# Quantised context projection, grouped-query attention and mixture-of-experts transformer layer

A Trainium2 kernel in raw Bass, and a series of changes to it. Each change is traced through the code, then its result is given.

The kernel runs four stages: a block-quantised projection of normalised tokens against a context, attention over 4 key-value groups with 4 query heads each, a router, and 8 experts. In each stage every engine has its own instruction stream, and counting semaphores order the streams; `FREE` gives some counts a starting credit. Attention works through group and batch pairs numbered `it`, and `FILL` places the next pair's projections, norms and transposes between the score, softmax and value steps of the current one. In attention, fp32 operands are split into a high part, written by the scalar engine, and a low part, written by the vector or pool engine, and products use the three pairs in `SPLITS`. Eight PSUM banks are shared: 0 and 1 for projections and outputs, 3 and 4 for scores, 5 and 6 for probability transposes, 7 for values, while `TR` names the banks of the query and key transposes.

## The inputs

The reference program's inputs, by name, type and shape:

~~~text
x: float32 [4, 512, 512]
ctx_2048: float32 [4, 512, 512]
L0_ffn_attn_norm_w: float32 [512]
L0_ffn_q_w: float32 [2048, 512]
L0_ffn_k_w: float32 [512, 512]
L0_ffn_v_w: float32 [512, 512]
L0_ffn_o_w: float32 [512, 2048]
L0_ffn_q_norm_w: float32 [128]
L0_ffn_k_norm_w: float32 [128]
L0_ffn_ffn_norm_w: float32 [512]
L0_ffn_gate_w: float32 [8, 512]
L0_ffn_wg: float32 [8, 352, 512]
L0_ffn_wu: float32 [8, 352, 512]
L0_ffn_wd: float32 [8, 512, 352]
~~~

## The kernel

This version passes the check below. Parts that the changes do not touch are left out, as marked.

~~~python
import concourse.bass as bass
from concourse import mybir
from contextlib import ExitStack
F32 = mybir.dt.float32
F32R = mybir.dt.float32r
BF16 = mybir.dt.bfloat16
U32 = mybir.dt.uint32
I32 = mybir.dt.int32
ALU = mybir.AluOpType
ACT = mybir.ActivationFunctionType
AX = mybir.AxisListType
B, S, D = 4, 512, 512
P = 128
NT = B * S // P
TT = S // P
KC = D // P
HD = 128
HQ, HKV = 16, 4
G = HQ // HKV
E, I = 8, 352
IC = -(-I // P)
IP = IC * P
FP8_MAX = 448.0
RSQRT_MAGIC = float(0x5F3759DF)
EXPONENT_BITS = 0x7F800000
FP8_LEAST_NORMAL = 2.0 ** -6
FP8_ROUND = 1.5 * 2.0 ** 20
SPLITS = ((0, 0), (0, 1), (1, 0))
class Steps:
    def __init__(self, engine, sem, base=0):
        self.engine, self.sem, self.base, self.n = engine, sem, base, 0
    def done(self, ins):
        self.n += 1
        ins.then_inc(self.sem, 1)
    def wait(self):
        self.engine.wait_ge(self.sem, self.base + self.n)
    def chain(self, ins):
        self.done(ins)
        self.wait()
def wait_apart(engine, passed, sem, value):
    engine.wait_ge(sem, value)
    engine.sem_inc(passed, 1)
def rsqrt(nc, chain, out, x, t, u):
    chain(nc.vector.tensor_scalar(u.bitcast(U32), x.bitcast(U32), 1, None, ALU.logical_shift_right))
    chain(nc.vector.tensor_scalar(out.bitcast(I32), u.bitcast(I32), -1.0, RSQRT_MAGIC, ALU.mult, ALU.add))
    for _ in range(3):
        chain(nc.vector.tensor_tensor(t, out, out, ALU.mult))
        chain(nc.vector.scalar_tensor_tensor(u, t, -0.5, x, ALU.mult, ALU.mult))
        chain(nc.vector.scalar_tensor_tensor(out, u, 1.5, out, ALU.add, ALU.mult))
def build(nc, x, ctxT, w_attn, wqkvo, qn, kn, cos, sin, w_ffn, gateT, wexp, ident_d, mask_d, ranklow_d, out):
    ctx = ExitStack()
    with ctx:
        acc = ctx.enter_context(nc.sbuf_tensor("acc", [P, NT, D], F32))
        ident = ctx.enter_context(nc.sbuf_tensor("ident", [P, P], F32))
        identb = ctx.enter_context(nc.sbuf_tensor("identb", [P, P], BF16))
        x1_dram = nc.dram_tensor("x1_scratch", (P, NT, D), F32, kind="Internal").ap()
        hT_dram = nc.dram_tensor("hT_scratch", (B, P, 2 * KC * S), F32, kind="Internal").ap()
        quant_projection(nc, x, ctxT, w_attn, ident_d, acc, ident, identb, x1_dram, hT_dram)
        attention(nc, wqkvo, qn, kn, cos, sin, mask_d, acc, ident, identb, hT_dram)
        with ExitStack() as moe:
            tokT = [moe.enter_context(nc.sbuf_tensor(f"tokT_{n}", [P, KC, B * S], F32R)) for n in ("hi", "lo")]
            combine = moe.enter_context(nc.sbuf_tensor("combine", [P, NT, E], F32))
            router(nc, w_ffn, gateT, ranklow_d, acc, ident, tokT, combine, x1_dram)
            experts(nc, wexp, acc, tokT, combine, out)
def quant_projection(nc, x, ctxT, w_attn, ident_d, acc, ident, identb, x1_dram, hT_dram):
    with ExitStack() as ctx:
        def sb(name, shape, dt=F32):
            return ctx.enter_context(nc.sbuf_tensor(name, shape, dt))
        def sem(name):
            return ctx.enter_context(nc.semaphore(name))
# ... lines 71 to 97 left out
        part = [ctx.enter_context(nc.psum_tensor(f"part{i}", [P, S], F32)) for i in range(KC)]
        trq = [ctx.enter_context(nc.psum_tensor(f"trq{i}", [P, KC, P], BF16)) for i in range(2)]
        trh = [ctx.enter_context(nc.psum_tensor(f"trh{i}", [P, S], F32)) for i in range(2)]
# ... lines 101 to 111 left out
        def _(sp):
# ... lines 113 to 117 left out
            with sp.Fori(0, B) as b:
                sp.wait_ge(x1_ready, b + 1)
                sp.dma_start(x1_dram[:, bass.ds(b * TT, TT), :], xs[:, bass.ds(b * TT, TT), :]).then_inc(x1_saved, 16)
                sp.wait_ge(lo_ready, TT * (b + 1))
                for i in range(2):
                    sp.dma_start(hT_dram[bass.ds(b, 1), :, i * KC * S:(i + 1) * KC * S].rearrange("b p n -> (b p) n"),
                                 hT[i][:, :, :].rearrange("p c n -> p (c n)").bitcast(F32)).then_inc(hT_saved, 16)
            sp.wait_ge(x1_saved, 16 * B)
            sp.wait_ge(hT_saved, 32 * B)
        @block.scalar
        def _(act):
# ... lines 129 to 132 left out
            with act.Fori(0, B) as b:
# ... lines 134 to 139 left out
                for t in range(TT):
                    act.wait_ge(trq_done, TT * b + t + 1)
                    nc.scalar.activation(xqT[:, t, :, :], trq[t % 2][:, :, :], ACT.Copy).then_inc(xqT_ready, 1)
                act.wait_ge(hT_saved, 32 * b)
                for t in range(TT):
# ... lines 145 to 150 left out
        def _(pool):
            pool.wait_ge(ctx_colmax, 1)
            nc.gpsimd.partition_all_reduce(camaxall[:, :], camax[:, :], P, bass.bass_isa.ReduceOp.max).then_inc(ctx_max, 1)
            with pool.Fori(0, B) as b:
                pool.wait_ge(ctx_magic, b + 1)
                nc.gpsimd.tensor_tensor(cv[:, :], cv[:, :], cm[:, :], ALU.add).then_inc(pool_step, 1)
                pool.wait_ge(pool_step, (TT + 1) * b + 1)
                nc.gpsimd.tensor_tensor(cq[:, :, :].rearrange("p c n -> p (c n)"), cv[:, :], cm[:, :], ALU.subtract).then_inc(ctx_quant, 1)
                for t in range(TT):
                    pool.wait_ge(magic_ready, TT * b + t + 1)
                    nc.gpsimd.tensor_tensor(v[:, t, :], v[:, t, :], m[:, t, :], ALU.add).then_inc(pool_step, 1)
                    pool.wait_ge(pool_step, (TT + 1) * b + t + 2)
                    nc.gpsimd.tensor_tensor(xq[:, t, :], v[:, t, :], m[:, t, :], ALU.subtract).then_inc(xq_ready, 1)
        @block.tensor
        def _(pe):
            pe.wait_ge(identb_ready, 1)
            with pe.Fori(0, B) as b:
                for t in range(TT):
                    pe.wait_ge(xq_ready, TT * b + t + 1)
                    if t >= 2:
                        pe.wait_ge(xqT_ready, TT * b + t - 1)
                    for k in range(KC):
                        last = nc.tensor.transpose(trq[t % 2][:, k, :], xq[:, t, k * P:(k + 1) * P], identb[:, :])
                    last.then_inc(trq_done, 1)
                pe.wait_ge(ctx_quant, b + 1)
                for t in range(TT):
                    pe.wait_ge(xqT_ready, TT * b + t + 1)
                    for k in range(KC):
                        if t:
                            pe.wait_ge(part_used, TT * KC * b + KC * (t - 1) + k + 1)
                        nc.tensor.matmul(part[k][:, :], xqT[:, t, k, :], cq[:, k, :], start=True, stop=True).then_inc(part_done, 1)
                for t in range(TT):
                    pe.wait_ge(hn_ready, TT * b + t + 1)
                    if t >= 2:
                        pe.wait_ge(lo_ready, TT * b + t - 1)
                    for k in range(KC):
                        last = nc.tensor.transpose(trh[t % 2][:, k * P:(k + 1) * P], hn[:, t, k * P:(k + 1) * P], ident[:, :])
                    last.then_inc(trh_done, 1)
        @block.vector
        def _(dve):
            pre = Steps(dve, dve_step)
            for b in range(B):
                dve.wait_ge(ctx_in[b], 16)
                last = nc.vector.tensor_reduce(camax[:, b * 16:(b + 1) * 16],
                                               cs[:, b * KC:(b + 1) * KC, :].rearrange("p c (n k) -> p (c n) k", k=P),
                                               AX.X, ALU.max, apply_absolute_value=True)
            last.then_inc(ctx_colmax, 1)
            dve.wait_ge(ctx_max, 1)
# ... lines 199 to 206 left out
            with dve.Fori(0, B) as b:
                own = Steps(dve, dve_step, pre.n + b * per_batch)
                def moments(tile):
                    for t in range(TT):
                        own.done(nc.vector.bn_stats(stats[:, t, :], tile(t)))
                    wait_apart(dve, passed, dve_step, own.base + own.n)
                    for t in range(TT):
                        own.done(nc.vector.bn_aggr(mv[:, t, :], stats[:, t, :]))
                    own.wait()
                moments(lambda t: xs[:, bass.ds(b * TT + t, 1), :].rearrange("p a d -> p (a d)"))
                own.chain(nc.vector.tensor_scalar(var[:, :], mv[:, :, 1], 1e-5, None, ALU.add))
                rsqrt(nc, own.chain, rstd[:, :], var[:, :], t1[:, :], t2[:, :])
                for t in range(TT):
                    own.chain(nc.vector.tensor_scalar(xhat[:, t, :], xs[:, bass.ds(b * TT + t, 1), :].rearrange("p a d -> p (a d)"),
                                                      mv[:, t, 0:1], rstd[:, t:t + 1], ALU.subtract, ALU.mult))
                own.chain(nc.vector.tensor_reduce(amax[:, :], xhat[:, :, :].rearrange("p t (k d) -> p (t k) d", d=P), AX.X, ALU.max,
                                                  apply_absolute_value=True))
                own.chain(nc.vector.tensor_scalar(amax[:, :], amax[:, :], 1e-4, None, ALU.max))
                own.chain(nc.vector.reciprocal(ainv[:, :], amax[:, :]))
                nc.vector.tensor_scalar(ainv[:, :], ainv[:, :], FP8_MAX, None, ALU.mult).then_inc(xhat_ready, 1)
                cblock = cs[:, bass.ds(b * KC, KC), :].rearrange("p c (n k) -> p (c n) k", k=P)
                own.chain(nc.vector.tensor_tensor(cv[:, :].rearrange("p (a k) -> p a k", k=P), cblock,
                                                  cinv[:, bass.ds(b * 16, 16)].unsqueeze(2).broadcast_to([P, 16, P]), ALU.mult))
                own.chain(nc.vector.tensor_scalar(cm[:, :].bitcast(U32), cv[:, :].bitcast(U32), EXPONENT_BITS, None, ALU.bitwise_and))
                nc.vector.tensor_scalar(cm[:, :], cm[:, :], FP8_LEAST_NORMAL, FP8_ROUND, ALU.max, ALU.mult).then_inc(ctx_magic, 1)
                own.chain(nc.vector.tensor_scalar(ascale[:, :], amax[:, :], 1.0 / FP8_MAX, None, ALU.mult))
                for t in range(TT):
                    own.done(nc.vector.tensor_tensor(comb[:, t, :, :], cscale[:, bass.ds(b * 16, 16)].rearrange("p (k n) -> p k n", n=4),
                                                     ascale[:, t * KC:(t + 1) * KC].unsqueeze(2).broadcast_to([P, KC, 4]), ALU.mult))
                for t in range(TT):
# ... lines 237 to 239 left out
                for t in range(TT):
                    for k in range(KC):
                        dve.wait_ge(part_done, TT * KC * b + KC * t + k + 1)
                        if k:
                            dve.wait_ge(part_used, TT * KC * b + KC * t + k)
                        for n in range(4):
                            x1 = xs[:, bass.ds(b * TT + t, 1), n * P:(n + 1) * P].rearrange("p a d -> p (a d)")
                            last = nc.vector.scalar_tensor_tensor(x1, part[k][:, n * P:(n + 1) * P], comb[:, t, k, n:n + 1], x1,
                                                                  ALU.mult, ALU.add)
                        last.then_inc(part_used, 1)
                wait_apart(dve, passed, part_used, TT * KC * (b + 1))
                moments(lambda t: xs[:, bass.ds(b * TT + t, 1), :].rearrange("p a d -> p (a d)"))
                own.chain(nc.vector.tensor_scalar(var[:, :], mv[:, :, 1], 1e-5, None, ALU.add))
                rsqrt(nc, own.chain, rstd[:, :], var[:, :], t1[:, :], t2[:, :])
                for t in range(TT):
                    own.done(nc.vector.tensor_scalar(acc[:, bass.ds(b * TT + t, 1), :].rearrange("p a d -> p (a d)"),
                                                     xs[:, bass.ds(b * TT + t, 1), :].rearrange("p a d -> p (a d)"),
                                                     mv[:, t, 0:1], rstd[:, t:t + 1], ALU.subtract, ALU.mult))
                own.chain(nc.vector.tensor_tensor(t1[:, :], rstd[:, :], rstd[:, :], ALU.mult))
# ... lines 259 to 262 left out
                for t in range(TT):
                    nc.vector.tensor_scalar(hn[:, t, :], acc[:, bass.ds(b * TT + t, 1), :].rearrange("p a d -> p (a d)"),
                                            rstd[:, t:t + 1], None, ALU.mult).then_inc(hn_ready, 1)
                for t in range(TT):
                    dve.wait_ge(hi_ready, TT * b + t + 1)
                    for k in range(KC):
                        last = nc.vector.scalar_tensor_tensor(hT[1][:, k, t * P:(t + 1) * P], trh[t % 2][:, k * P:(k + 1) * P],
                                                              wcol[:, k:k + 1], hT[0][:, k, t * P:(t + 1) * P].bitcast(F32),
                                                              ALU.mult, ALU.subtract)
                    last.then_inc(lo_ready, 1)
                assert own.n == per_batch, own.n
LOOP1_STEPS = 75
FILL = {(0, 1): [("u", 4)], (0, 2): [("q", 0)], (0, 3): [("kv", 0), ("q", 1)],
        (1, 1): [("kv", 1)], (1, 2): [("q", 2)], (1, 3): [("kv", 2)],
        (2, 1): [("q", 3)], (2, 2): [("kv", 3)], (2, 3): [("n", 0), ("o", 0)],
        (3, 1): [("o", 1)], (3, 2): [("m", 0), ("o", 2)], (3, 3): [("t", 0), ("t", 1), ("t", 2), ("o", 3), ("t", 3)]}
def attention(nc, wqkvo, qn, kn, cos, sin, mask_d, acc, ident, identb, hT_dram):
    with ExitStack() as ctx:
        def sb(name, shape, dt=F32):
            return ctx.enter_context(nc.sbuf_tensor(name, shape, dt))
        def sem(name):
            return ctx.enter_context(nc.semaphore(name))
        CH = 512
        NCH, RING, QKV = 10, 5, 6
        R = G * HD + HD
        KEYS = [(q + 1) * P for q in range(TT)]
        P_AT = [sum(KEYS[:q]) for q in range(TT)]
        QS = [S - j * P for j in range(TT)]
        PT_AT = [sum(QS[:j]) for j in range(TT)]
        hT = sb("hTb", [P, 2, KC, S], F32R)
        stage = [sb(f"stage{i}", [P, CH]) for i in range(RING)]
# ... lines 294 to 298 left out
        kT = [[sb(f"kT{i}_{n}", [P, S], F32R) for n in ("hi", "lo")] for i in range(2)]
        v = [[sb(f"v{i}_{n}", [P, TT, HD], F32R) for n in ("hi", "lo")] for i in range(2)]
        prob = [sb(f"prob{i}", [P, sum(KEYS)]) for i in range(2)]
        pT = [sb(f"pT_{n}", [P, sum(QS)], F32R) for n in ("hi", "lo")]
        aT = [[sb(f"aT{i}_{n}", [P, G, S], F32R) for n in ("hi", "lo")] for i in range(2)]
        mask = sb("mask", [P, P], BF16)
        ssum = sb("ssum", [P, TT, G + 1])
        rn = sb("rn", [P, TT, G + 1])
        n1, n2, n15 = (sb(n, [P, TT * (G + 1)]) for n in ("n1", "n2", "n15"))
        scale = [sb(f"scale{i}", [P, TT, G]) for i in range(2)]
        nscale = [sb(f"nscale{i}", [P, TT, G]) for i in range(2)]
        top, bias = sb("top", [P, G * TT]), sb("bias", [P, G * TT])
        total, rtotal = sb("total", [P, G * TT]), sb("rtotal", [P, G * TT])
        bank = [ctx.enter_context(nc.psum_tensor(f"bank{i}", [P, S], F32)) for i in range(8)]
        SC, PT, PV = 3, 5, 7
        TR = (2, PT, PT + 1, 2, 2)
        const_in, ht_in, mask_ready = sem("const_in2"), sem("ht_in"), sem("mask_ready")
        stage_in = [sem(f"stage_in{i}") for i in range(RING)]
        w_hi, w_split = sem("w_hi"), sem("w_split")
        projq, projkv = sem("projq"), sem("projkv")
        q_squared, kv_squared = sem("q_squared"), sem("kv_squared")
        q_rotated, kv_rotated, rope_added, k_ready = sem("q_rotated"), sem("kv_rotated"), sem("rope_added"), sem("k_ready")
        qk_tr, qk_hi, qk_lo = sem("qk_tr"), sem("qk_hi"), sem("qk_lo")
        scored, biased, exp_done, inverted = sem("scored"), sem("biased"), sem("exp_done"), sem("inverted")
        prob_ready, prob3_ready, norm_seed, norm_done, pool_own = (sem(n) for n in ("prob_ready", "prob3_ready", "norm_seed", "norm_done", "pool_own"))
        pt_tr, pt_hi, pt_lo, pv_step = sem("pt_tr"), sem("pt_hi"), sem("pt_lo"), sem("pv_step")
        at_hi, at_lo, o_done, o_added = sem("at_hi"), sem("at_lo"), sem("o_done"), sem("o_added")
        dve_own = sem("dve_own")
        FREE = {exp_done: 2, pt_lo: 2, pv_step: 4, at_lo: 1, o_added: 8, o_done: 5, projkv: 1, projq: 1, q_rotated: 1,
                q_squared: 1, kv_rotated: 1, kv_squared: 1, rope_added: 2, qk_lo: 1}
        block = ctx.enter_context(nc.Block())
        def wq(i, k):
            return w[i][:, k * CH:(k + 1) * CH]
        def wkv(i, k):
            return w[i][:, G * CH + k * 2 * HD:G * CH + (k + 1) * 2 * HD]
        def wo(i, h):
            return w[i][:, (QKV + h) * CH:(QKV + h + 1) * CH]
        def batches(engine, attend):
            attend(0, 0, True, False)
            with engine.Fori(0, HKV - 1) as g:
                for b in range(1, B):
                    attend(g, b, False, False)
                attend(g + 1, 0, False, False)
            for b in range(1, B):
                attend(HKV - 1, b, False, b == B - 1)
        def fill(h, place, handlers, first, last):
            for kind, i in FILL.get((h, place), ()):
                if kind in handlers and not (first and kind == "o") and not (last and kind not in "ou"):
                    handlers[kind](i)
        @block.sync
        def _(sp):
            def load(g, c, slot):
                src = wqkvo[g, c, :, :] if isinstance(g, int) else wqkvo[bass.ds(g, 1), c, :, :].rearrange("g p n -> (g p) n")
                sp.dma_start(stage[slot][:, :], src).then_inc(stage_in[slot], 16)
            def load_group(g, chunks):
                for i in chunks:
                    sp.wait_ge(w_split, NCH * g + QKV + i - RING + 1)
                    load(g if i < NCH - QKV else g + 1, (QKV + i) % NCH, (QKV + i) % RING)
# ... lines 357 to 369 left out
        def _(pool):
            def add_rope(j, t):
                pool.wait_ge(kv_rotated, FREE[kv_rotated] + TT * j + t + 1)
                nc.gpsimd.tensor_tensor(r[:, t, :], r[:, t, :], rot[t % 2][:, :], ALU.add).then_inc(rope_added, 1)
            def split_lo(s, c):
                pool.wait_ge(w_hi, s + 1)
                sl = slice(c * CH, (c + 1) * CH)
                nc.gpsimd.tensor_tensor(w[1][:, sl], stage[c % RING][:, :], w[0][:, sl].bitcast(F32),
                                        ALU.subtract).then_inc(w_split, 1)
# ... lines 379 to 390 left out
            def normalise(it, h, q):
                pool.wait_ge(inverted, 16 * it + 4 * h + q + 1)
                p = prob[h % 2][:, P_AT[q]:P_AT[q] + KEYS[q]]
                nc.gpsimd.tensor_tensor(p, p, rtotal[:, 4 * h + q:4 * h + q + 1].broadcast_to([P, KEYS[q]]), ALU.mult).then_inc(prob_ready, 1)
            def attend(g, b, first, last):
                it = 4 * g + b
                work = {"kv": lambda t: add_rope(it + 1, t), "n": lambda _: newton(it + 1)}
                for h in range(G):
                    normalise(it, h, 0)
                    normalise(it, h, 1)
                    fill(h, 1, work, first, last)
                    normalise(it, h, 2)
                    fill(h, 2, work, first, last)
                    fill(h, 3, work, first, last)
                if b == 0:
                    for c in range(QKV, NCH):
                        split_lo(NCH * g + c, c)
                if b == 2 and not (isinstance(g, int) and g == HKV - 1):
                    for c in range(QKV):
                        split_lo(NCH * (g + 1) + c, c)
# ... lines 411 to 417 left out
            batches(pool, attend)
        @block.tensor
        def _(pe):
            def project(g, b, t, kv):
# ... lines 422 to 426 left out
                if kv:
                    pe.wait_ge(kv_rotated, FREE[kv_rotated] + TT * j + t)
                else:
                    pe.wait_ge(q_rotated, FREE[q_rotated] + TT * j + t)
                if t == 0:
                    pe.wait_ge(o_added, TT * j)
                o = bank[1][:, 0:2 * HD] if kv else bank[0][:, :]
                for k in range(KC):
                    for n, (a, c) in enumerate(SPLITS):
                        last = nc.tensor.matmul(o, hT[:, a, k, t * P:(t + 1) * P], wkv(c, k) if kv else wq(c, k),
                                                start=(k == 0 and n == 0), stop=(k == KC - 1 and n == 2))
                last.then_inc(projkv if kv else projq, 1)
            def transpose_qk(j, i):
                if i == 0:
                    pe.wait_ge(k_ready, j + 1)
                if i in (0, 3, 4):
                    pe.wait_ge(qk_lo, FREE[qk_lo] + (G + 1) * j + {0: 0, 3: 1, 4: 4}[i])
                at = G * HD if i == 0 else (i - 1) * HD
                for t in range(TT):
                    last = nc.tensor.transpose(bank[TR[i]][:, t * P:(t + 1) * P], r[:, t, at:at + HD], ident[:, :])
                last.then_inc(qk_tr, 1)
            def score(it, b, h, q):
                if q == 0:
                    pe.wait_ge(qk_lo, FREE[qk_lo] + (G + 1) * it + h + 2)
                pe.wait_ge(exp_done, FREE[exp_done] + 16 * it + 4 * h + q - 1)
                o = bank[SC + q % 2]
                for n, (a, c) in enumerate(SPLITS):
                    nc.tensor.matmul(o[:, 0:KEYS[q]], qT[a][:, h, q * P:(q + 1) * P], kT[b % 2][c][:, 0:KEYS[q]], start=(n == 0), stop=False)
                nc.tensor.matmul(o[:, q * P:(q + 1) * P], identb[:, :], mask[:, :], start=False, stop=True).then_inc(scored, 1)
            def transpose_p(s, h, j):
                if j == 0:
                    pe.wait_ge(prob_ready, 3 * s + 3)
                    pe.wait_ge(prob3_ready, s + 1)
                pe.wait_ge(pt_lo, FREE[pt_lo] + 4 * s + j - 1)
                for q in range(j, TT):
                    last = nc.tensor.transpose(bank[PT + j % 2][:, (q - j) * P:(q - j + 1) * P],
                                               prob[h % 2][:, P_AT[q] + j * P:P_AT[q] + (j + 1) * P], ident[:, :])
                last.then_inc(pt_tr, 1)
            def values(s, b, h, j):
                if h == 0 and j == 0:
                    pe.wait_ge(kv_rotated, FREE[kv_rotated] + s + TT)
                if j == 0:
                    pe.wait_ge(at_lo, FREE[at_lo] + s)
                pe.wait_ge(pt_lo, FREE[pt_lo] + 4 * s + j + 1)
                for n, (a, c) in enumerate(SPLITS):
                    last = nc.tensor.matmul(bank[PV][:, j * P:S], v[b % 2][a][:, j, :], pT[c][:, PT_AT[j]:PT_AT[j] + QS[j]],
                                            start=(j == 0 and n == 0), stop=(j == TT - 1 and n == 2))
                last.then_inc(pv_step, 1)
            def output(g, b, t, projected):
# ... lines 476 to 484 left out
                for h in range(G):
                    for n, (a, c) in enumerate(SPLITS):
                        last = nc.tensor.matmul(bank[t % 2][:, :], aT[b % 2][a][:, h, t * P:(t + 1) * P], wo(c, h),
                                                start=(h == 0 and n == 0), stop=(h == G - 1 and n == 2))
                last.then_inc(o_done, 1)
            def attend(g, b, first, last):
                it = 4 * g + b
                gn, bn = (g, b + 1) if b < B - 1 else (g + 1, 0)
                gp, bp = (g, b - 1) if b else (g - 1, B - 1)
                work = {"q": lambda t: project(gn, bn, t, False), "kv": lambda t: project(gn, bn, t, True),
                        "o": lambda t: output(gp, bp, t, not last), "t": lambda i: transpose_qk(it + 1, i),
                        "u": lambda i: transpose_qk(it, i)}
                for h in range(G):
                    s, hp = G * it + h - 1, (h - 1) % G
                    bv = b if h else b - 1
                    before = not (first and h == 0)
                    score(it, b, h, 0)
                    score(it, b, h, 1)
                    fill(h, 1, work, first, last)
                    if before:
                        transpose_p(s, hp, 0)
                        transpose_p(s, hp, 1)
                    score(it, b, h, 2)
                    fill(h, 2, work, first, last)
                    if before:
                        values(s, bv, hp, 0)
                        transpose_p(s, hp, 2)
                        values(s, bv, hp, 1)
                        transpose_p(s, hp, 3)
                    score(it, b, h, 3)
                    if before:
                        values(s, bv, hp, 2)
                        values(s, bv, hp, 3)
                    fill(h, 3, work, first, last)
            pe.sem_inc(projkv, FREE[projkv])
            pe.sem_inc(projq, FREE[projq])
# ... lines 521 to 523 left out
            for t in range(TT):
                project(0, 0, t, False)
                project(0, 0, t, True)
            for i in range(G):
                transpose_qk(0, i)
# ... lines 529 to 538 left out
        def _(act):
            def load_hT(j, bn):
                act.dma_start(hT[:, :, :, :].rearrange("p a k n -> p (a k n)").bitcast(F32), hT_dram[bn]).then_inc(ht_in, 16)
            def split_hi(s, c, nth):
                act.wait_ge(stage_in[c % RING], 16 * nth)
                nc.scalar.activation(w[0][:, c * CH:(c + 1) * CH], stage[c % RING][:, :], ACT.Copy).then_inc(w_hi, 1)
            def square_q(j, t):
                act.wait_ge(projq, FREE[projq] + TT * j + t + 1)
                act.wait_ge(rope_added, FREE[rope_added] + TT * j + t - 1)
                for h in range(G):
                    last = nc.scalar.activation(rot[t % 2][:, h * HD:(h + 1) * HD], bank[0][:, h * HD:(h + 1) * HD], ACT.Square,
                                                accum_out=ssum[:, t, h:h + 1])
                last.then_inc(q_squared, 1)
            def square_kv(j, b, t, more):
                act.wait_ge(projkv, FREE[projkv] + TT * j + t + 1)
                nc.scalar.activation(v[b % 2][0][:, t, :], bank[1][:, HD:2 * HD], ACT.Copy)
                nc.scalar.activation(rot[t % 2][:, G * HD:R], bank[1][:, 0:HD], ACT.Square, accum_out=ssum[:, t, G:G + 1]).then_inc(kv_squared, 1)
                if t == TT - 1 and more:
                    load_hT(j + 1, (b + 1) % B)
            def exponentials(it, b, h, q):
                act.wait_ge(biased, 16 * it + 4 * h + q + 1)
                nc.scalar.activation(prob[h % 2][:, P_AT[q]:P_AT[q] + KEYS[q]], bank[SC + q % 2][:, 0:KEYS[q]], ACT.Exp,
                                     bias=bias[:, 4 * h + q:4 * h + q + 1], scale=scale[b % 2][:, q, h:h + 1],
                                     accum_out=total[:, 4 * h + q:4 * h + q + 1]).then_inc(exp_done, 1)
            def hi_p(s, j):
                act.wait_ge(pt_tr, 4 * s + j + 1)
                act.wait_ge(pv_step, FREE[pv_step] + 4 * s + j - 3)
                nc.scalar.activation(pT[0][:, PT_AT[j]:PT_AT[j] + QS[j]], bank[PT + j % 2][:, 0:QS[j]], ACT.Copy).then_inc(pt_hi, 1)
            def hi_attn(s, b, h):
                act.wait_ge(pv_step, FREE[pv_step] + 4 * s + 4)
                if h == 0:
                    act.wait_ge(o_done, FREE[o_done] + s - TT)
                nc.scalar.activation(aT[b % 2][0][:, h, :], bank[PV][:, :], ACT.Copy).then_inc(at_hi, 1)
            def hi_qk(j, bn, i):
                act.wait_ge(qk_tr, (G + 1) * j + i + 1)
                o = kT[bn % 2][0][:, :] if i == 0 else qT[0][:, i - 1, :]
                nc.scalar.activation(o, bank[TR[i]][:, :], ACT.Copy).then_inc(qk_hi, 1)
            def attend(g, b, first, last):
                it, bn = 4 * g + b, (b + 1) % B
                final = isinstance(g, int) and g == HKV - 1
                work = {"q": lambda t: square_q(it + 1, t), "kv": lambda t: square_kv(it + 1, bn, t, not (final and b == 2)),
                        "t": lambda i: hi_qk(it + 1, bn, i), "u": lambda i: hi_qk(it, b, i)}
                for h in range(G):
                    s, hp = G * it + h - 1, (h - 1) % G
                    before = not (first and h == 0)
                    exponentials(it, b, h, 0)
                    exponentials(it, b, h, 1)
                    if before:
                        hi_p(s, 0)
                        hi_p(s, 1)
                    exponentials(it, b, h, 2)
                    fill(h, 1, work, first, last)
                    if before:
                        hi_p(s, 2)
                        hi_p(s, 3)
                    fill(h, 2, work, first, last)
                    exponentials(it, b, h, 3)
                    if before:
                        hi_attn(s, b if h else b - 1, hp)
                    fill(h, 3, work, first, last)
                if b == 0:
                    act.wait_ge(o_done, FREE[o_done] + 4 * TT * g)
                    for c in range(QKV, NCH):
                        split_hi(NCH * g + c, c, 2 * g + c // RING + 1)
                if b == 2 and not final:
                    act.wait_ge(projkv, FREE[projkv] + 4 * TT * (g + 1))
                    for c in range(QKV):
                        split_hi(NCH * (g + 1) + c, c, 2 * (g + 1) + c // RING + 1)
            for s in (exp_done, q_squared, kv_squared):
                act.sem_inc(s, FREE[s])
            load_hT(0, 0)
            for c in range(QKV):
                split_hi(c, c, c // RING + 1)
            for t in range(TT):
                square_q(0, t)
                square_kv(0, 0, t, True)
            for i in range(G):
                hi_qk(0, 0, i)
            batches(act, attend)
            for j in range(TT):
# ... lines 619 to 621 left out
        def _(dve):
            def rotate(j, t, kv):
# ... lines 624 to 632 left out
                H = HD // 2
# ... lines 634 to 639 left out
            def rest_kv(j, b, t):
                rotate(j, t, True)
                nc.vector.tensor_tensor(v[b % 2][1][:, t, :], bank[1][:, HD:2 * HD], v[b % 2][0][:, t, :].bitcast(F32),
                                        ALU.subtract).then_inc(kv_rotated, 1)
            def start_norms(j, own):
                flat, u = ssum[:, :, :].rearrange("p t h -> p (t h)"), n1[:, :]
                own.chain(nc.vector.tensor_scalar(flat, flat, 0.5 / HD, 0.5e-6, ALU.mult, ALU.add))
                own.chain(nc.vector.tensor_scalar(u.bitcast(U32), flat.bitcast(U32), 1, None, ALU.logical_shift_right))
                nc.vector.tensor_scalar(rn[:, :, :].rearrange("p t h -> p (t h)").bitcast(I32), u.bitcast(I32), -1.0,
                                        RSQRT_MAGIC - 2.0 ** 22, ALU.mult, ALU.add).then_inc(norm_seed, 1)
            def apply_norms(j, b, own):
                dve.wait_ge(norm_done, j + 1)
                dve.wait_ge(rope_added, FREE[rope_added] + TT * (j + 1))
                k = r[:, :, G * HD:R]
                nc.vector.tensor_tensor(k, k, rn[:, :, G:G + 1].broadcast_to([P, TT, HD]), ALU.mult).then_inc(k_ready, 1)
                own.done(nc.vector.tensor_scalar(scale[b % 2][:, :, :], rn[:, :, 0:G], HD ** -0.5, None, ALU.mult))
                own.chain(nc.vector.tensor_scalar(nscale[b % 2][:, :, :], rn[:, :, 0:G], -HD ** -0.5, None, ALU.mult))
            def maxima(it, b, h, q, own):
                n = 4 * h + q
                dve.wait_ge(scored, 16 * it + n + 1)
                own.chain(nc.vector.tensor_reduce(top[:, n:n + 1], bank[SC + q % 2][:, 0:KEYS[q]], AX.X, ALU.max))
                nc.vector.tensor_tensor(bias[:, n:n + 1], top[:, n:n + 1], nscale[b % 2][:, q, h:h + 1], ALU.mult).then_inc(biased, 1)
            def invert(it, h, q):
                n = 4 * h + q
                dve.wait_ge(exp_done, FREE[exp_done] + 16 * it + n + 1)
                nc.vector.reciprocal(rtotal[:, n:n + 1], total[:, n:n + 1]).then_inc(inverted, 1)
                if q == TT - 1:
                    dve.wait_ge(inverted, 16 * it + n + 1)
                    p = prob[h % 2][:, P_AT[q]:P_AT[q] + KEYS[q]]
                    nc.vector.tensor_scalar(p, p, rtotal[:, n:n + 1], None, ALU.mult).then_inc(prob3_ready, 1)
            def lo_p(s, j):
                dve.wait_ge(pt_hi, 4 * s + j + 1)
                sl = slice(PT_AT[j], PT_AT[j] + QS[j])
                nc.vector.tensor_tensor(pT[1][:, sl], bank[PT + j % 2][:, 0:QS[j]], pT[0][:, sl].bitcast(F32), ALU.subtract).then_inc(pt_lo, 1)
            def lo_attn(s, b, h):
                dve.wait_ge(at_hi, s + 1)
                nc.vector.tensor_tensor(aT[b % 2][1][:, h, :], bank[PV][:, :], aT[b % 2][0][:, h, :].bitcast(F32), ALU.subtract).then_inc(at_lo, 1)
            def lo_qk(j, bn, i):
                dve.wait_ge(qk_hi, (G + 1) * j + i + 1)
                hi, lo = (kT[bn % 2][0][:, :], kT[bn % 2][1][:, :]) if i == 0 else (qT[0][:, i - 1, :], qT[1][:, i - 1, :])
                nc.vector.tensor_tensor(lo, bank[TR[i]][:, :], hi.bitcast(F32), ALU.subtract).then_inc(qk_lo, 1)
            def add_output(o, b, t):
                dve.wait_ge(o_done, FREE[o_done] + TT * o + t + 1)
                a = acc[:, b * TT + t, :]
                nc.vector.tensor_tensor(a, bank[t % 2][:, :], a, ALU.add).then_inc(o_added, 1)
            def attend(g, b, first, last):
                it, bn = 4 * g + b, (b + 1) % B
                own = Steps(dve, dve_own, pre.n + NORM_STEPS + (NORM_STEPS + 4 * G) * it)
# ... lines 688 to 716 left out
            H = HD // 2
# ... lines 718 to 746 left out
NORM_STEPS = 4
NEWTON_STEPS = 11
def router(nc, w_ffn, gateT, ranklow_d, acc, ident, tokT, combine, x1_dram):
    with ExitStack() as ctx:
        def sb(name, shape, dt=F32):
            return ctx.enter_context(nc.sbuf_tensor(name, shape, dt))
        def sem(name):
            return ctx.enter_context(nc.semaphore(name))
# ... lines 755 to 768 left out
        tr = [ctx.enter_context(nc.psum_tensor(f"tr{i}", [P, S], F32)) for i in range(2)]
        pl = ctx.enter_context(nc.psum_tensor("pl", [P, S], F32))
        plt = ctx.enter_context(nc.psum_tensor("plt", [P, TT, P], F32))
# ... lines 772 to 777 left out
        def _(sp):
            sp.dma_start(wcol[:, :], w_ffn).then_inc(const_in, 16)
            sp.dma_start(gate[:, :, :], gateT.rearrange("c p e -> p c e")).then_inc(const_in, 16)
            sp.dma_start(low[:, :, :].rearrange("p a b -> p (a b)"), ranklow_d.broadcast_to([P, E * E])).then_inc(const_in, 16)
            sp.dma_start(x1[:, :, :], x1_dram).then_inc(x1_in, 16)
        @block.gpsimd
        def _(pool):
            pool.wait_ge(x1_in, 16)
            with pool.Fori(0, B) as b:
                pool.wait_ge(hn_ready, TT * (b + 1))
                a = acc[:, bass.ds(b * TT, TT), :].rearrange("p t d -> p (t d)")
                nc.gpsimd.tensor_tensor(a, a, x1[:, bass.ds(b * TT, TT), :].rearrange("p t d -> p (t d)"), ALU.add).then_inc(x1_added, 1)
            pool.wait_ge(x1_added, B)
        @block.scalar
# ... lines 792 to 831 left out
        def _(dve):
# ... lines 833 to 837 left out
            with dve.Fori(0, B) as b:
# ... lines 839 to 852 left out
                dve.wait_ge(lt_tr, b + 1)
                nc.vector.tensor_copy(logits[:, bass.ds(b * TT, TT), :], plt[:, :, 0:E]).then_inc(logit_ready, 1)
                assert own.n == ROUTER_STEPS, own.n
            dve.wait_ge(logit_ready, B)
# ... lines 857 to 877 left out
ROUTER_STEPS = 12
CW = 768
NCW = 6
def experts(nc, wexp, acc, tokT, combine, out):
    with ExitStack() as ctx:
        def sb(name, shape, dt=F32):
            return ctx.enter_context(nc.sbuf_tensor(name, shape, dt))
        def sem(name):
            return ctx.enter_context(nc.semaphore(name))
# ... lines 887 to 890 left out
        bank = [ctx.enter_context(nc.psum_tensor(f"ebank{i}", [P, S], F32)) for i in range(8)]
        DOWN = 4
# ... lines 893 to 896 left out
        FREE = {w_split: 2, gate_done: 2, h_lo: 2, down_done: 17, added: 4}
        STEPS = 2 * B
        block = ctx.enter_context(nc.Block())
        def wgu(eh, part, up, k, c):
            at = up * KC * IP + k * IP + c * P
            return w[eh][part][:, at:at + P]
        def wdown(eh, part, c):
            at = 2 * KC * IP + c * D
            return w[eh][part][:, at:at + D]
        @block.sync
        def _(sp):
            with sp.Fori(0, E // 2) as g:
                for i in range(2 * NCW):
                    sp.wait_ge(w_split, FREE[w_split] + 2 * NCW * g + i - 1)
                    sp.dma_start(stage[i % 2][:, :], wexp[bass.ds(2 * g + i // NCW, 1), i % NCW, :, :].rearrange("g p n -> (g p) n")
                                 ).then_inc(stage_in[i % 2], 16)
            for b in range(B):
                sp.wait_ge(added, FREE[added] + TT * ((E - 1) * B + b + 1))
                sp.dma_start(out[b * S:(b + 1) * S, :].rearrange("(t p) d -> p t d", p=P), acc[:, b * TT:(b + 1) * TT, :]).then_inc(stored, 16)
            sp.wait_ge(stored, 16 * B)
# ... lines 917 to 942 left out
            def down(g, n, t):
                eh = n // B
                if t == 0:
                    pe.wait_ge(h_lo, FREE[h_lo] + IC * (STEPS * g + n + 1))
                pe.wait_ge(added, FREE[added] + TT * (STEPS * g + n) + t - 3)
                for c in range(IC):
                    for i, (a, m) in enumerate(SPLITS):
                        last = nc.tensor.matmul(bank[DOWN + t][:, :], h[n % 2][a][:, c, t * P:(t + 1) * P], wdown(eh, m, c),
                                                start=(c == 0 and i == 0), stop=(c == IC - 1 and i == 2))
                last.then_inc(down_done, 1)
# ... lines 953 to 977 left out
            def add(g, n, t):
                tile = (n % B) * TT + t
                dve.wait_ge(down_done, FREE[down_done] + TT * (STEPS * g + n) + t + 1)
                nc.vector.scalar_tensor_tensor(acc[:, tile, :], bank[DOWN + t][:, :],
                                               combine[:, tile, bass.ds(2 * g + n // B, 1)], acc[:, tile, :],
                                               ALU.mult, ALU.add).then_inc(added, 1)
# ... lines 984 to 999 left out
def kernel(x, ctx_2048, L0_ffn_attn_norm_w, L0_ffn_q_w, L0_ffn_k_w, L0_ffn_v_w, L0_ffn_o_w, L0_ffn_q_norm_w, L0_ffn_k_norm_w,
# ... lines 1001 to 1038 left out
    args = [nc.dram_tensor(n, a.shape, mybir.dt.from_np(a.dtype), kind="ExternalInput").ap() for n, a in arrays.items()]
    out = nc.dram_tensor("out", (B * S, D), F32, kind="ExternalOutput").ap()
# ... lines 1041 to 1044 left out
~~~

## The check

Each version is built for the chip and then run in the instruction-level simulator with its race detector on. The run must end, and the outputs must be finite and agree with the reference within bounds. A version can fail by a data race (a PSUM bank conflict among them), a semaphore race, a deadlock, NaN or inf, wrong values, a read of memory that it has not written, or a refusal by the build. The simulator fills memory that was never written with NaN and refuses most reads of bytes that still belong to an earlier tile.

## Change 1, to the kernel above

~~~diff
--- before.py
+++ after.py
@@ -577,25 +577,26 @@
                 it, bn = 4 * g + b, (b + 1) % B
                 final = isinstance(g, int) and g == HKV - 1
                 work = {"q": lambda t: square_q(it + 1, t), "kv": lambda t: square_kv(it + 1, bn, t, not (final and b == 2)),
-                        "t": lambda i: hi_qk(it + 1, bn, i), "u": lambda i: hi_qk(it, b, i)}
+                        "t": lambda i: hi_qk(it + 1, bn, i)}
                 for h in range(G):
                     s, hp = G * it + h - 1, (h - 1) % G
                     before = not (first and h == 0)
                     exponentials(it, b, h, 0)
                     exponentials(it, b, h, 1)
+                    fill(h, 1, work, first, last)
                     if before:
                         hi_p(s, 0)
                         hi_p(s, 1)
                     exponentials(it, b, h, 2)
-                    fill(h, 1, work, first, last)
+                    fill(h, 2, work, first, last)
                     if before:
                         hi_p(s, 2)
                         hi_p(s, 3)
-                    fill(h, 2, work, first, last)
                     exponentials(it, b, h, 3)
+                    fill(h, 3, work, first, last)
                     if before:
                         hi_attn(s, b if h else b - 1, hp)
-                    fill(h, 3, work, first, last)
+                    fill(h, 4, work, first, last)
                 if b == 0:
                     act.wait_ge(o_done, FREE[o_done] + 4 * TT * g)
                     for c in range(QKV, NCH):
~~~

On the scalar engine, the `"u"` handler is dropped from `work`, the `fill` calls for places 1 to 3 move earlier, and a `fill(h, 4, ...)` is added. Two things are to be checked: whether `square_q` and `square_kv` ahead of `hi_p` and `hi_attn` form no circular wait, and whether `qk_hi` and `qT[0]` still receive head 3's part for every `lo_qk` and `score` that needs it.

In `attend(0, 0, True, False)` at head 0, `before` is False, so neither `hi_p` nor `hi_attn` is issued. Of the moved `fill` calls only `fill(0, 1, ...)` passes an instruction there, `exponentials` with `q` of 2, and its one entry, `("u", 4)`, no longer has a handler. `FILL` has no place 4, so `fill(h, 4, ...)` issues nothing. What differs at this head is the missing `hi_qk(0, 0, 4)`.

`qk_hi` rises only in `hi_qk`. The start-up loop gives 4, and `fill` now skips `("u", 4)`. The vector engine's `lo_qk(0, 0, 4)` needs `qk_hi` of 5. The scalar engine's next `hi_qk` is `("t", 0)` at (3, 3), which needs `qk_tr` of 6. The tensor engine makes that sixth transpose after `score(0, 0, 3, 0)`, which needs `qk_lo` of 1 + 5 = 6, and the fifth `lo_qk` is the one waiting. The circle is closed.

The Trainium skill, page "PSUM — Partial Sum Buffer", calls vector queues strict FIFO. `("q", 0)` lies behind `("u", 4)` in `FILL`, so `q_rotated` stays at 1 + 4 while `project` with `t` of 1 waits for 6, and the pool's `normalise` starves on `inverted`.

Verdict: it deadlocks.

Result: the version deadlocked.

~~~text
DeadlockException: Deadlock detected!
simulate(): machine quiescent with 50 timeline(s) still parked — deadlock:
  core 0 I-1098: parked on SemWait { wait: SyncWait { sync_type: semaphore, id: 156, ant_name: Some("inverted"), wait_mode: sem_ge_imm, wait_value: Some(3), wait_reg: None }, receive_overhead_ns: 35 }
  core 0 I-1100: parked on DeviceAcquire { device: Engine { engine: Pool, component: WAIT_STAGE }, role: OTHER, parts: DeviceParts { mask: 65535, mode: 0 } }
  core 0 I-1102: parked on DeviceAcquire { device: Engine { engine: Pool, component: WAIT_STAGE }, role: OTHER, parts: DeviceParts { mask: 65535, mode: 0 } }
  core 0 I-1104: parked on DeviceAcquire { device: Engine { engine: Pool, component: WAIT_STAGE }, role: OTHER, parts: DeviceParts { mask: 65535, mode: 0 } }
[cut]
~~~

## Change 2, to the kernel above

This one passes the check and is taken as given; later changes start from it.

~~~diff
--- before.py
+++ after.py
@@ -275,7 +275,7 @@
 FILL = {(0, 1): [("u", 4)], (0, 2): [("q", 0)], (0, 3): [("kv", 0), ("q", 1)],
         (1, 1): [("kv", 1)], (1, 2): [("q", 2)], (1, 3): [("kv", 2)],
         (2, 1): [("q", 3)], (2, 2): [("kv", 3)], (2, 3): [("n", 0), ("o", 0)],
-        (3, 1): [("o", 1)], (3, 2): [("m", 0), ("o", 2)], (3, 3): [("t", 0), ("t", 1), ("t", 2), ("o", 3), ("t", 3)]}
+        (3, 1): [("m", 0), ("o", 1)], (3, 2): [("o", 2)], (3, 3): [("t", 0), ("t", 1), ("t", 2), ("o", 3), ("t", 3)]}
 def attention(nc, wqkvo, qn, kn, cos, sin, mask_d, acc, ident, identb, hT_dram):
     with ExitStack() as ctx:
         def sb(name, shape, dt=F32):
@@ -311,7 +311,7 @@
         total, rtotal = sb("total", [P, G * TT]), sb("rtotal", [P, G * TT])
         bank = [ctx.enter_context(nc.psum_tensor(f"bank{i}", [P, S], F32)) for i in range(8)]
         SC, PT, PV = 3, 5, 7
-        TR = (2, PT, PT + 1, 2, 2)
+        TR = (PT, PT + 1, 2, PT, 2)
         const_in, ht_in, mask_ready = sem("const_in2"), sem("ht_in"), sem("mask_ready")
         stage_in = [sem(f"stage_in{i}") for i in range(RING)]
         w_hi, w_split = sem("w_hi"), sem("w_split")
@@ -439,8 +439,8 @@
             def transpose_qk(j, i):
                 if i == 0:
                     pe.wait_ge(k_ready, j + 1)
-                if i in (0, 3, 4):
-                    pe.wait_ge(qk_lo, FREE[qk_lo] + (G + 1) * j + {0: 0, 3: 1, 4: 4}[i])
+                if i >= 2:
+                    pe.wait_ge(qk_lo, FREE[qk_lo] + (G + 1) * j + {2: 0, 3: 1, 4: 3}[i])
                 at = G * HD if i == 0 else (i - 1) * HD
                 for t in range(TT):
                     last = nc.tensor.transpose(bank[TR[i]][:, t * P:(t + 1) * P], r[:, t, at:at + HD], ident[:, :])
@@ -501,6 +501,8 @@
                     score(it, b, h, 0)
                     score(it, b, h, 1)
                     fill(h, 1, work, first, last)
+                    if h == int(first):
+                        pe.wait_ge(qk_lo, FREE[qk_lo] + (G + 1) * it + G)
                     if before:
                         transpose_p(s, hp, 0)
                         transpose_p(s, hp, 1)
@@ -586,8 +588,8 @@
                     if before:
                         hi_p(s, 0)
                         hi_p(s, 1)
+                    fill(h, 1, work, first, last)
                     exponentials(it, b, h, 2)
-                    fill(h, 1, work, first, last)
                     if before:
                         hi_p(s, 2)
                         hi_p(s, 3)
~~~

## Change 3, on top of change 2

~~~diff
--- before.py
+++ after.py
@@ -439,8 +439,8 @@
             def transpose_qk(j, i):
                 if i == 0:
                     pe.wait_ge(k_ready, j + 1)
-                if i >= 2:
-                    pe.wait_ge(qk_lo, FREE[qk_lo] + (G + 1) * j + {2: 0, 3: 1, 4: 3}[i])
+                if i in (0, 3, 4):
+                    pe.wait_ge(qk_lo, FREE[qk_lo] + (G + 1) * j + {0: 0, 3: 1, 4: 4}[i])
                 at = G * HD if i == 0 else (i - 1) * HD
                 for t in range(TT):
                     last = nc.tensor.transpose(bank[TR[i]][:, t * P:(t + 1) * P], r[:, t, at:at + HD], ident[:, :])
~~~

In `transpose_qk`, the `qk_lo` waits move from `i` of 2, 3 and 4 to 0, 3 and 4, with the count for 4 raised to 4. Two things are to be checked: whether `transpose_qk` with `i` of 2 writes `bank[2]` only after the preceding group's last `lo_qk` has read it, and whether each new `qk_lo` count is reachable while the tensor engine waits.

At (3, 3) the tensor engine takes `("t", 0)`, `("t", 1)`, `("t", 2)` in that order. Entry 0 waits for `qk_lo` of FREE + 5j, which counts all five `lo_qk` of group j - 1, including entry 4's read of `bank[2]`. Entry 2 has no wait of its own, but it is issued behind entry 0. The Trainium skill, page "TensorE: Matmul & The Clock Gate", says matmuls start in program order, so entry 2 writes `bank[2]` after that read.

Entry 0's count was already required by `score` for head 3 with `q` of 0: FREE + 5it + 5 equals FREE + 5j for j = it + 1. Entry 3 needs `lo_qk(j, bn, 0)`, fed by the transpose of entry 0, already issued; that call is also the reader of bank 5, which entry 3 overwrites. Entry 4 needs four `lo_qk` of group j. Entries 0 to 3 were transposed at the preceding (3, 3) or in the start-up loop, so `qk_tr` reaches 5j + 4 without it. The third of the four is entry 2's read of `bank[2]`. Every count can be reached and guards its bank.

Verdict: it passes the check.

Result: the version passed the check.

## Change 4, on top of change 2

~~~diff
--- before.py
+++ after.py
@@ -275,7 +275,7 @@
 FILL = {(0, 1): [("u", 4)], (0, 2): [("q", 0)], (0, 3): [("kv", 0), ("q", 1)],
         (1, 1): [("kv", 1)], (1, 2): [("q", 2)], (1, 3): [("kv", 2)],
         (2, 1): [("q", 3)], (2, 2): [("kv", 3)], (2, 3): [("n", 0), ("o", 0)],
-        (3, 1): [("m", 0), ("o", 1)], (3, 2): [("o", 2)], (3, 3): [("t", 0), ("t", 1), ("t", 2), ("o", 3), ("t", 3)]}
+        (3, 1): [("o", 1)], (3, 2): [("m", 0), ("o", 2)], (3, 3): [("t", 0), ("t", 1), ("t", 2), ("o", 3), ("t", 3)]}
 def attention(nc, wqkvo, qn, kn, cos, sin, mask_d, acc, ident, identb, hT_dram):
     with ExitStack() as ctx:
         def sb(name, shape, dt=F32):
~~~

The `("m", 0)` entry in `FILL` moves from place `(3, 1)` to `(3, 2)`, ahead of `("o", 2)`. Two things are to be checked: whether `apply_norms` still increments `k_ready` before the vector engine reaches any wait that depends on `transpose_qk`, and whether `r`, `scale` and `nscale` are written only when no earlier reader still needs them and before their next readers.

Among the tensor engine's printed calls, only `transpose_qk` with `i` of 0 waits on `k_ready`, and for the next group it stands at (3, 3). Head 3's `score` needs `qk_lo` of FREE + 5it + 5, which belongs to group it, and `("o", 2)` is issued by the tensor engine before (3, 3). The first vector wait that depends on a `transpose_qk` of group it + 1 is in `lo_qk` for `("t", 0)`, also at (3, 3). `("m", 0)` at (3, 2) lies ahead of it, so `k_ready` rises in time.

`apply_norms` multiplies the key columns of `r` after `rope_added` shows all four `add_rope` finished, and the transpose of those columns waits on `k_ready`. `scale` and `nscale` are indexed by the next batch's parity, last read in iteration it - 1. `norm_done` comes from `newton`, which the pool issues after `normalise(it, 2, 2)`; that needed `inverted`, hence `exp_done` of iteration it. The scalar queue is in order, so every exponential of it - 1, and the `biased` each waited for, is finished. `own.chain` waits out both writes before the next `maxima`, and `exponentials` wait for `biased`.

Verdict: it passes the check.

Result: the version passed the check.
